# Reordering the kernel's head: split x load, bias copies on the scalar queue, first LayerNorm modulation shared by two engines, and new PSUM banks for the first two batches

A Trainium2 kernel in raw Bass, reviewed for correctness before it was run.

## The reference

~~~python
import numpy as np
import jax
import jax.numpy as jnp
def _softmax(x, axis=-1):
    return jax.nn.softmax(x, axis=axis)
def _gelu(x):
    return jax.nn.gelu(x, approximate=True)
def _silu(x):
    return jax.nn.silu(x)
def _sigmoid(x):
    return jax.nn.sigmoid(x)
def _layernorm(x, axis=-1, eps=1e-05):
    m = jnp.mean(x, axis=axis, keepdims=True)
    v = jnp.var(x, axis=axis, keepdims=True)
    return (x - m) / jnp.sqrt(v + eps)
def _scatter_add(tgt, idx, src, axis=0):
    return tgt.at[idx].add(src)
def _segment_sum(src, seg, n):
    return jax.ops.segment_sum(src, seg, n)
kernel_name = 'mk_adaln_d1_jaxref_r8_c9245c'
def setup_inputs(seed: int=0):
    np.random.seed(seed)
    _w = jnp.asarray
    def _L0_attn_setup():
        import jax, jax.numpy as jnp
        import numpy as np
        HEAD_NUM = 16
        ROPE_BASE = 10000.0
        def _rotate_half(x):
            x_even = x[..., ::2]
            x_odd = x[..., 1::2]
            return jnp.stack((-x_odd, x_even), axis=-1).reshape(x.shape)
        def _rope_cos_sin(seq_len, head_dim):
            half = head_dim // 2
            inv_freq = 1.0 / ROPE_BASE ** (jnp.arange(half, dtype=jnp.float32) / half)
            t = jnp.arange(seq_len, dtype=jnp.float32)
            freqs = t[:, None] * inv_freq[None, :]
            cos = jnp.repeat(jnp.cos(freqs), 2, axis=-1)
            sin = jnp.repeat(jnp.sin(freqs), 2, axis=-1)
            return (cos, sin)
        key = jax.random.key(seed)
        ks = jax.random.split(key, 9)
        B, S, H = (2, 256, 256)
        std = 1.0 / np.sqrt(H)
        return {'x': jax.random.normal(ks[0], (B, S, H), jnp.float32), 'Wq': jax.random.normal(ks[1], (H, H), jnp.float32) * std, 'bq': jax.random.normal(ks[2], (H,), jnp.float32) * std, 'Wk': jax.random.normal(ks[3], (H, H), jnp.float32) * std, 'bk': jax.random.normal(ks[4], (H,), jnp.float32) * std, 'Wv': jax.random.normal(ks[5], (H, H), jnp.float32) * std, 'bv': jax.random.normal(ks[6], (H,), jnp.float32) * std, 'Wo': jax.random.normal(ks[7], (H, H), jnp.float32) * std, 'bo': jax.random.normal(ks[8], (H,), jnp.float32) * std}
    _L0_attn_in = _L0_attn_setup()
    def _L0_ffn_setup():
        import jax, jax.numpy as jnp
        import numpy as np
        TOP_K = 8
        CAPACITY = 128
        key = jax.random.key(seed)
        k1, k2, k3, k4 = jax.random.split(key, 4)
        B, S, H, E, I = (2, 128, 256, 64, 96)
        hidden_states = jax.random.normal(k1, (B, S, H), dtype=jnp.float32)
        router_weight = jax.random.normal(k2, (E, H), dtype=jnp.float32) * 0.02
        gate_up_proj = jax.random.normal(k3, (E, H, 2 * I), dtype=jnp.float32) * 0.02
        down_proj = jax.random.normal(k4, (E, I, H), dtype=jnp.float32) * 0.02
        return {'hidden_states': hidden_states, 'router_weight': router_weight, 'gate_up_proj': gate_up_proj, 'down_proj': down_proj}
    _L0_ffn_in = _L0_ffn_setup()
    _L0_c = _w((lambda *s: np.random.randn(*s).astype(np.float32) * 0.05)(4, 256))
    _L0_wmod = _w((lambda *s: np.random.randn(*s).astype(np.float32) * 0.05)(256, 6 * 256) * 256 ** (-0.5))
    _d = {'L0_attn_x': _L0_attn_in['x'], 'L0_attn_Wq': _L0_attn_in['Wq'], 'L0_attn_bq': _L0_attn_in['bq'], 'L0_attn_Wk': _L0_attn_in['Wk'], 'L0_attn_bk': _L0_attn_in['bk'], 'L0_attn_Wv': _L0_attn_in['Wv'], 'L0_attn_bv': _L0_attn_in['bv'], 'L0_attn_Wo': _L0_attn_in['Wo'], 'L0_attn_bo': _L0_attn_in['bo'], 'L0_ffn_router_weight': _L0_ffn_in['router_weight'], 'L0_ffn_gate_up_proj': _L0_ffn_in['gate_up_proj'], 'L0_ffn_down_proj': _L0_ffn_in['down_proj'], 'L0_c': _L0_c, 'L0_wmod': _L0_wmod}
    _x0 = _d['L0_attn_x']
    _d['L0_attn_x'] = jax.random.normal(jax.random.fold_in(jax.random.key(seed), 1), (4, 256, 256), dtype=_x0.dtype)
    del _x0
    return _d
def reference(L0_attn_x, L0_attn_Wq, L0_attn_bq, L0_attn_Wk, L0_attn_bk, L0_attn_Wv, L0_attn_bv, L0_attn_Wo, L0_attn_bo, L0_ffn_router_weight, L0_ffn_gate_up_proj, L0_ffn_down_proj, L0_c, L0_wmod):
    def _L0_attn_ref(x, Wq, bq, Wk, bk, Wv, bv, Wo, bo):
        import jax, jax.numpy as jnp
        import numpy as np
        HEAD_NUM = 16
        ROPE_BASE = 10000.0
        def _rotate_half(x):
            x_even = x[..., ::2]
            x_odd = x[..., 1::2]
            return jnp.stack((-x_odd, x_even), axis=-1).reshape(x.shape)
        def _rope_cos_sin(seq_len, head_dim):
            half = head_dim // 2
            inv_freq = 1.0 / ROPE_BASE ** (jnp.arange(half, dtype=jnp.float32) / half)
            t = jnp.arange(seq_len, dtype=jnp.float32)
            freqs = t[:, None] * inv_freq[None, :]
            cos = jnp.repeat(jnp.cos(freqs), 2, axis=-1)
            sin = jnp.repeat(jnp.sin(freqs), 2, axis=-1)
            return (cos, sin)
        B, S, H = x.shape
        nh = HEAD_NUM
        d = H // nh
        scale = jnp.float32(np.sqrt(d))
        def proj(W, b):
            y = x @ W.T + b
            return y.reshape(B, S, nh, d).transpose(0, 2, 1, 3)
        Q = proj(Wq, bq)
        K = proj(Wk, bk)
        V = proj(Wv, bv)
        cos, sin = _rope_cos_sin(S, d)
        Q = Q * cos + _rotate_half(Q) * sin
        K = K * cos + _rotate_half(K) * sin
        scores = jnp.einsum('bhqd,bhkd->bhqk', Q, K) / scale
        causal = jnp.tril(jnp.ones((S, S), dtype=bool))
        scores = jnp.where(causal, scores, jnp.float32(-jnp.inf))
        attn = jax.nn.softmax(scores, axis=-1)
        out = jnp.einsum('bhqk,bhkd->bhqd', attn, V)
        out = out.transpose(0, 2, 1, 3).reshape(B, S, H)
        return out @ Wo.T + bo
    def _L0_ffn_ref(hidden_states, router_weight, gate_up_proj, down_proj):
        import jax, jax.numpy as jnp
        import numpy as np
        TOP_K = 8
        CAPACITY = 128
        B, S, H = hidden_states.shape
        E = router_weight.shape[0]
        K, C = (TOP_K, CAPACITY)
        x = hidden_states.reshape(-1, H)
        logits = x @ router_weight.T
        probs = jax.nn.softmax(logits, axis=-1)
        topw, topi = jax.lax.top_k(probs, K)
        topw = topw / jnp.sum(topw, axis=-1, keepdims=True)
        flat_e = topi.reshape(-1)
        oh = jax.nn.one_hot(flat_e, E, dtype=jnp.int32)
        pos = jnp.take_along_axis(jnp.cumsum(oh, axis=0), flat_e[:, None], axis=1)[:, 0] - 1
        x_rep = jnp.repeat(x, K, axis=0)
        xe = jnp.zeros((E, C, H), x.dtype).at[flat_e, pos].set(x_rep, mode='drop')
        gu = jnp.einsum('ech,ehf->ecf', xe, gate_up_proj)
        g, u = jnp.split(gu, 2, axis=-1)
        h = jax.nn.silu(g) * u
        ye = jnp.einsum('eci,eih->ech', h, down_proj)
        valid = pos < C
        y_flat = jnp.where(valid[:, None], ye[flat_e, jnp.minimum(pos, C - 1)], 0.0)
        y = jnp.sum(y_flat.reshape(-1, K, H) * topw.reshape(-1, K)[..., None], axis=1)
        return y.reshape(B, S, H)
    x = L0_attn_x
    mod = (_silu(L0_c) @ L0_wmod).reshape(L0_c.shape[0], 6, 1, -1)
    sa, ca, ga, sb, cb, gb = (mod[:, 0], mod[:, 1], mod[:, 2], mod[:, 3], mod[:, 4], mod[:, 5])
    ga = (2 * (ga >= 0) - 1) * jnp.maximum(jnp.abs(ga), 0.25)
    gb = (2 * (gb >= 0) - 1) * jnp.maximum(jnp.abs(gb), 0.25)
    h = _layernorm(x, axis=-1) * (1 + ca) + sa
    x = x + ga * _L0_attn_ref(h, L0_attn_Wq, L0_attn_bq, L0_attn_Wk, L0_attn_bk, L0_attn_Wv, L0_attn_bv, L0_attn_Wo, L0_attn_bo)
    h = _layernorm(x, axis=-1) * (1 + cb) + sb
    x = x + gb * _L0_ffn_ref(h, L0_ffn_router_weight, L0_ffn_gate_up_proj, L0_ffn_down_proj)
    return x
_drawn_inputs = setup_inputs
def setup_inputs(seed=0):
    import zlib
    import numpy as np
    out = dict(_drawn_inputs(seed))
    spreads = {}
    factors = {'L0_attn_bq': 8.0,
     'L0_attn_bk': 8.0,
     'L0_attn_bv': 3.63,
     'L0_attn_bo': 3.779,
     'L0_ffn_router_weight': 8.0,
     'L0_ffn_gate_up_proj': 8.0,
     'L0_ffn_down_proj': 8.0}
    for name, (base, spread) in spreads.items():
        noise = np.random.default_rng([zlib.crc32(name.encode()), seed]).standard_normal(out[name].shape)
        drawn = base * np.exp(spread * noise) if base else spread * noise
        out[name] = jnp.asarray(drawn.astype(out[name].dtype))
    for name, factor in factors.items():
        out[name] = (out[name] * factor).astype(out[name].dtype)
    return out
~~~

## The kernel before

This version passed the check below.

Parts that the change does not touch are left out, as marked.

~~~python
import concourse.bass as bass
from concourse import mybir
from contextlib import ExitStack
def adaln_moe_program(nc, x, wqkvT, bias, woT, routerT, gate_up, down, cond, wmod,
                      rope, consts, token_ids, token_row, out):
    FP32, BF16, FP16 = mybir.dt.float32, mybir.dt.bfloat16, mybir.dt.float16
    I32, U32, FP32R = mybir.dt.int32, mybir.dt.uint32, mybir.dt.float32r
    ACT, ALU, AX = mybir.ActivationFunctionType, mybir.AluOpType, mybir.AxisListType
    B, S, H = x.shape
    P = 128
    TPB = S // P
    HC = H // P
    NH = 16
    D = H // NH
    E, _, GU = gate_up.shape
    I = GU // 2
    K = 8
    CAP = 128
    TOK = B * S
    SLOTS = E * CAP
    ROW = H + 4
    NACC = 3
    RING = 16
    SPREAD = tuple(range(8, 58, 7))
    OWN = SPREAD + tuple(range(E - 4, E))
    ADDED = tuple(e for e in range(E) if e not in OWN)
    NADD = len(ADDED)
    NPICK = len(OWN)
    NSPREAD = len(SPREAD)
    QUARTER = TOK // 4
    LOW_BITS = 12
    CUTS = 4
    ACCROWS = TOK + CAP
    EW = HC * (GU + 1) + H
    EARLY = 32
    GRP = 8
    SCALE = 1.0 / float(D) ** 0.5
    EPS = 1e-5
    FAR = -3.0e38
    BIGSLOT = 2 * SLOTS
    BEHIND = (6, 7)
    SCATTERED = K * (B * TPB - 1) - len(BEHIND)
    slot_rows = nc.dram_tensor("slot_rows", [SLOTS, ROW], FP32, kind="Internal").ap()
    sums = [nc.dram_tensor(f"sum{a}", [ACCROWS, H], FP32, kind="Internal").ap() for a in range(NACC)]
    mod_dram = nc.dram_tensor("mod_rows", [B, 2 * H], FP32, kind="Internal").ap()
    ctx = ExitStack()
    with ctx:
        def sb(name, shape, dt=FP32):
            return ctx.enter_context(nc.sbuf_tensor(name, shape, dt))
        def sem(name):
            return ctx.enter_context(nc.semaphore(name))
# ... lines 52 to 62 left out
        NXE = 8
# ... lines 64 to 90 left out
        SC = TPB * S - P
# ... lines 92 to 112 left out
        AFTER_PV = 5
        AFTER_O = 8
        AFTER_RESIDUAL = 11
        AFTER_QK = 19
        ANYTIME = 28
# ... lines 118 to 167 left out
        sel = early([TPB, E], BF16)
        seen = early([TPB + 1, E], BF16)
        code = early([2, TPB, E])
        code8 = sb("code8", [P, TPB, K])
        slot_idx = sb("slot_idx", [P, TPB, K], U32)
        bank = [ctx.enter_context(nc.psum_tensor(f"bank{i}", [P, 512], FP32)) for i in range(8)]
        bank16 = [b[:, :].bitcast(FP16) for b in bank]
        bankb = [b[:, :].bitcast(BF16) for b in bank]
        s_c = sem("consts_loaded")
        s_rt = sem("rope_and_tokens_loaded")
        s_m = sem("wmod_loaded")
        s_x0 = sem("first_x_loaded")
        s_x = sem("x_loaded")
        s_w2 = sem("wo_and_router_loaded")
        s_w = sem("attn_weights_loaded")
        s_bias = sem("bias_loaded")
        s_b3 = sem("bias3_moved")
        s_md = sem("mod_stored")
        s_mb = sem("mod_broadcast")
        s_ew = sem("early_experts_loaded")
        s_lw = [sem(f"late_experts_loaded{n}") for n in range(5)]
        s_fill = sem("slots_filled")
        s_zero = sem("zero_row_ready")
        vch = sem("vector_chain")
        ach = sem("scalar_chain")
# ... lines 193 to 311 left out
        ALL = range(TPB)
# ... lines 313 to 325 left out
        def wait_rows_free(eng, b):
            eng.wait_ge(g_free, (1, 2, 1, 3)[b] if isinstance(b, int) else b + 1)
        def router_column(k, e0, e1):
            c = k * (GU + 1) + GU
# ... lines 330 to 344 left out
                eng.sem_clear(chain)
                n[0] = 0
            return link, clear
        @block.sync
        def _(sp):
            wm = wmod.rearrange("(k p) n -> p k n", p=P)
            xr = x.rearrange("b (t p) h -> p (b t) h", p=P)
            sp.dma_start(x_sb[:, 0:TPB, :], xr[:, 0:TPB, :]).then_inc(s_x0, 16)
            sp.dma_start(wmod_sb[:, :, 0:2 * H], wm[:, :, 0:2 * H]).then_inc(s_m0, 16)
            sp.dma_start(cst[:, :], consts).then_inc(s_c, 16)
            sp.dma_start(wqkv_sb, wqkvT.rearrange("(k p) n -> p k n", p=P)).then_inc(s_w, 16)
            sp.dma_start(rope_sb[:, :, :, :], rope.rearrange("(t p) a d -> p t a d", p=P)).then_inc(s_rt, 16)
            sp.dma_start(tok[:, :], token_ids).then_inc(s_rt, 16)
            sp.dma_start(x_sb[:, TPB:, :], xr[:, TPB:, :]).then_inc(s_x, 16)
            sp.wait_ge(g_bias, 1)
            for third in range(3):
                sp.dma_start(bias3[third:third + 1, :].rearrange("c (k n) -> c k n", n=P),
                             bias_p[:, third, :]).then_inc(s_b3, 16)
            sp.dma_start(wmod_sb[:, :, 2 * H:], wm[:, :, 2 * H:]).then_inc(s_m, 16)
            sp.dma_start(wo_sb, woT.rearrange("(k p) n -> p k n", p=P)).then_inc(s_w2, 16)
            sp.dma_start(router_sb[:, :, :], routerT.rearrange("(k p) n -> p k n", p=P)).then_inc(s_w2, 16)
            def load_experts(e0, n, s):
                some = bass.ds(e0, n)
                for k in range(HC):
                    sp.dma_start(expert_w[:, some, k * (GU + 1):k * (GU + 1) + GU],
                                 gate_up[some, k * P:(k + 1) * P, :].rearrange("e p f -> p e f")).then_inc(s, 16)
                sp.dma_start(expert_w[0:I, some, HC * (GU + 1):EW],
                             down[some, :, :].rearrange("e i h -> i e h")).then_inc(s, 16)
            sp.wait_ge(s_zero, 1)
            def fill_slots(n):
# ... lines 375 to 434 left out
            for b in range(B):
                sp.wait_ge(v_out, b + 1)
                sp.dma_start(out[b].rearrange("(t p) h -> p t h", p=P), x_sb[:, bass.ts(b, TPB), :]).then_inc(s_out, 16)
            sp.wait_ge(s_out, 16 * B)
        @block.gpsimd
        def _(pool):
# ... lines 441 to 447 left out
            link(nc.gpsimd.tensor_tensor(bias_f[:, 0, :], bias_f[:, 1, :], bias_p[:, 1, :], ALU.subtract))
            nc.gpsimd.tensor_copy(bias_p[:, 2, :], bias_f[:, 0, :]).then_inc(g_bias, 1)
            link(nc.gpsimd.memset(zero_row[:, :], 0.0))
            pool.wait_ge(s_rt, 32)
# ... lines 452 to 458 left out
            fresh_rows(0).then_inc(g_free, 1)
            pool.wait_ge(v_xn, 1)
            nc.gpsimd.memset(kz[:, :, :].bitcast(FP32), 0.0)
            pool.wait_ge(s_c, 16)
            nc.gpsimd.tensor_copy(ident16, ident)
            nc.gpsimd.memset(v_aug, 0.0).then_inc(g_zv, 1)
            pool.wait_ge(g_zv, 1)
            nc.gpsimd.memset(v_aug[:, :, :, D:D + 1], 1.0)
            nc.gpsimd.tensor_copy(identb, ident)
            nc.gpsimd.tensor_copy(maskb, cst[:, P:2 * P]).then_inc(g_csts, 1)
            nc.gpsimd.tensor_copy(maskTb, cst[:, 2 * P:3 * P])
            nc.gpsimd.tensor_copy(prefixb, cst[:, 3 * P:4 * P])
            nc.gpsimd.tensor_copy(pickb[:, :, :], cst[:, 4 * P:4 * P + NH, None].broadcast_to([P, NH, P])).then_inc(g_csts, 1)
            pool.wait_ge(a_mod, 1)
            pool.wait_ge(v_modT, 1)
            gate, sign, size = mod_rows[:, 1, :], mod_rows[:, 2, :], mod_rows[:, 0, :]
            link(nc.gpsimd.tensor_scalar(sign, gate, 0.0, 2.0, ALU.is_ge, ALU.mult))
            link(nc.gpsimd.tensor_scalar(sign, sign, 1.0, None, ALU.subtract))
            link(nc.gpsimd.tensor_tensor(size, gate, sign, ALU.mult))
            link(nc.gpsimd.tensor_scalar(size, size, 0.25, None, ALU.max))
            nc.gpsimd.tensor_tensor(gate, size, sign, ALU.mult).then_inc(g_gate, 1)
            pool.wait_ge(s_w2, 32)
            for k in range(HC):
                nc.gpsimd.tensor_copy(router_column(k, 0, EARLY), router_entries(k, 0, EARLY)).then_inc(g_rcol, 1)
            pool.wait_ge(s_fill, 16 * (8 + NACC))
# ... lines 484 to 516 left out
            def scatter(b):
# ... lines 518 to 520 left out
                if b < B - 2:
                    pool.wait_ge(v_slot, TPB * (b + 1))
                    nc.gpsimd.tensor_copy(sent_idx[:, b, :, :], idx[:, :, :])
                    nc.gpsimd.tensor_copy(sent[:, b, :, :], src[:, :, :]).then_inc(g_sent, 1)
                    pool.wait_ge(g_sent, b + 1)
                    src, idx = sent[:, b, :, :], sent_idx[:, b, :, :]
                for t in range(TPB):
                    pool.wait_ge(v_slot, TPB * b + t + 1)
                    for k in range(K):
# ... lines 530 to 533 left out
                        pool.indirect_dma_start(
                            slot_rows, bass.IndirectOffsetOnAxis(ap=idx[:, t, k:k + 1], axis=0),
                            src[:, t, :], None, bounds_check=last_slot,
                            oob_is_err=False).then_inc(g_scat, 16)
                        if b < B - 2 and (t, k) == (0, 0):
                            fresh_rows((1, B - 1)[b]).then_inc(g_free, 1)
            def scatter_last(t, k, signal):
                pool.indirect_dma_start(
                    slot_rows, bass.IndirectOffsetOnAxis(ap=slots_of(B - 1)[:, t, k:k + 1], axis=0),
                    rows_of(B - 1)[:, t, :], None, bounds_check=last_slot, oob_is_err=False).then_inc(signal, 16)
            for b in range(B - 1):
                scatter(b)
# ... lines 546 to 557 left out
            def add_expert(i, e):
# ... lines 559 to 561 left out
                if adds_before(i, a):
                    pool.wait_ge(added[a], 16 * adds_before(i, a))
                    pool.indirect_dma_start(sums[a], where, ye_ring[i % RING], None,
                                            compute_op=ALU.add).then_inc(added[a], 16)
                else:
                    pool.indirect_dma_start(sums[a], where, ye_ring[i % RING], None).then_inc(added[a], 16)
            for i, e in enumerate(ADDED):
                add_expert(i, e)
        @block.scalar
        def _(act):
            link, clear = linker(act, ach)
            nc.scalar.dma_start(condT[:, 0, :, :], cond).then_inc(s_ct, 16)
            nc.scalar.dma_start(bias_f[:, 0, :], bias).then_inc(s_bias, 16)
            act.wait_ge(s_ct, 16)
            nc.scalar.activation(condT[:, 1, :, :], condT[:, 0, :, :], ACT.Tanh, scale=0.5).then_inc(a_tanh, 1)
            nc.scalar.preload_act_table_set("natural_log_exp_and_others")
            def rstd_guess(rs):
                link(nc.scalar.activation(rs[:, 1, :], rs[:, 0, :], ACT.Ln))
                return nc.scalar.activation(rs[:, 2, :], rs[:, 1, :], ACT.Exp, scale=-0.5)
            act.wait_ge(v_var1, 1)
            rstd_guess(rs1[:, :, 0:TPB]).then_inc(a_rs1, 1)
            act.wait_ge(v_modT, 1)
            def front(it):
                act.wait_ge(p_xnT, it + 1)
                for k in range(HC):
                    nc.scalar.activation(h1T[:, k, :], bank[3][:, k * S:(k + 1) * S], ACT.Identity,
                                         bias=modT[:, k, bass.ts(it, 1)], scale=modT[:, 2 + k, bass.ts(it, 1)]).then_inc(a_h1T, 1)
            def high(it, t):
                act.wait_ge(v_rope, TPB * it + t + 1)
                nc.scalar.activation(q_split[:, t, :, 0:2, :], rope_part(t, 0), ACT.Copy).then_inc(a_hi, 1)
                nc.scalar.activation(k_split[:, t, :, 0::2, :], rope_part(t, 1), ACT.Copy).then_inc(a_hi, 1)
            def softmax(b, it):
                n = 0
                for g in range(4):
                    if g >= 2:
                        act.wait_ge(p_pv, 4 * b + g - 1)
                    for part in range(3):
                        act.wait_ge(p_s2, 12 * b + n + 1)
                        dst = probT[:, g % 2, part * 512:(part + 1) * 512]
                        nc.scalar.activation(dst, bank[4 + n % 3][:, :], ACT.Exp, scale=SCALE).then_inc(a_exp, 1)
                        n += 1
                    if it is not None and g in (1, 2):
                        high(it, g - 1)
                    if g >= 2:
                        half = g - 2
                        act.wait_ge(p_pv, 4 * b + 2 * half + 2)
                        nc.scalar.activation(att_sb[:, half, :], bank[7][:, :], ACT.Copy).then_inc(a_att, 1)
            def v_copy(it):
                act.wait_ge(p_v, TPB * (it + 1))
                nc.scalar.activation(v_aug[:, :, :, 0:D], bank[3][:, :].rearrange("p (t h d) -> p t h d", t=TPB, h=NH),
                                     ACT.Copy).then_inc(a_vaug, 1)
            def k_copy(it, t):
                act.wait_ge(p_qkT, 4 * it + 2 * t + 2)
                src = bank16[(0, 3)[t]].rearrange("p (g q) -> p g q", q=P)
                for half in range(2):
                    r = slice(64 * half, 64 * half + 64)
                    nc.scalar.activation(kz[r, half::2, t * P:(t + 1) * P], src[r, :, :], ACT.Copy).then_inc(a_kT, 1)
            def att_copy(ts, n, alt):
                act.wait_ge(p_attT, n)
                q = slice(ts[0] * P, (ts[-1] + 1) * P)
                nc.scalar.activation(attT[:, :, q], back_bank("attT", alt)[:, :].rearrange("p (k q) -> p k q", k=HC)[:, :, q],
                                     ACT.Copy).then_inc(a_attT, 1)
            def rstd(ts, n):
                act.wait_ge(v_x2, n)
                rstd_guess(rs2[:, :, tiles(ts)]).then_inc(a_rs2, 1)
            def h2_normalise(b, ts, n):
                act.wait_ge(v_nm, n)
                for t in ts:
                    nc.scalar.activation(r2[:, t, :], x_sb[:, TPB * b + t, :], ACT.Identity, bias=rs2[:, 1, t:t + 1],
                                         scale=rs2[:, 3, t:t + 1]).then_inc(a_xn2, 1)
            def h2_copy(b, ts, n, alt):
# ... lines 633 to 638 left out
            def rows_copy(b, ts, n, alt):
                act.wait_ge(p_rows, n)
                wait_rows_free(act, b)
                src = back_bank("h2T", alt)[:, :].rearrange("p (t h) -> p t h", t=TPB)
                nc.scalar.activation(rows_of(b)[:, tiles(ts), 0:H], src[:, tiles(ts), :], ACT.Copy).then_inc(a_rows, 1)
            def exp_sums(b, ts, n):
                act.wait_ge(v_top, n)
# ... lines 646 to 648 left out
            def negs(it):
                act.wait_ge(p_negT, it + 1)
                nc.scalar.activation(negT, bankb[0][:, 0:S], ACT.Copy).then_inc(a_negT, 1)
            def statistics(n0, n1):
                for n in range(n0, n1):
                    link(nc.scalar.activation(dump[:, n % TPB, :], x_sb[:, n, :], ACT.Identity, scale=1.0 / H,
                                              accum_out=mv1[:, n, 0:1]))
                link(nc.scalar.activation(neg_mean[:, n0:n1], mv1[:, n0:n1, 0], ACT.Copy, scale=-1.0 / float(H) ** 0.5))
                for n in range(n0, n1):
                    last = nc.scalar.activation(dump[:, n % TPB, :], x_sb[:, n, :], ACT.Square, scale=1.0 / float(H) ** 0.5,
                                                bias=neg_mean[:, n:n + 1], accum_out=mv1[:, n, 1:2])
                    if n < n1 - 1:
                        link(last)
                last.then_inc(a_stat, 1)
            front(0)
            act.wait_ge(s_x, 16)
            statistics(TPB, 2 * TPB)
            high(0, 0)
            high(0, 1)
            act.wait_ge(v_var1, 2)
            rstd_guess(rs1[:, :, TPB:2 * TPB]).then_inc(a_rs1, 1)
            act.wait_ge(g_csts, 1)
            v_copy(0)
            act.wait_ge(p_mod, 1)
            nc.scalar.activation(mod_rows[:, 1, :], bank[7][:, 0:P], ACT.Copy).then_inc(a_mod, 1)
            nc.scalar.activation(mod_rows[:, 3, :], bank[7][:, P:2 * P], ACT.Identity, bias=plus_one[:, :],
                                 scale=1.0).then_inc(a_mod, 1)
            k_copy(0, 0)
            k_copy(0, 1)
            front(1)
            statistics(2 * TPB, 3 * TPB)
            statistics(3 * TPB, B * TPB)
            negs(0)
            act.wait_ge(v_var1, 3)
            rstd_guess(rs1[:, :, 2 * TPB:]).then_inc(a_rs1, 1)
            def last_exp(n):
                if n >= 3:
                    act.wait_ge(p_pv, 4 * (B - 1) + (n - 2 if n < 8 else 5 + (n - 7) // 2))
                act.wait_ge(p_s2, 12 * (B - 1) + n + 1)
                nc.scalar.activation(probs_last(n), bank[1 + n % 2 if n < 4 else 4 + n % 3][:, :], ACT.Exp,
                                     scale=SCALE).then_inc(a_exp, 1)
            def last_att_copy(t):
# ... lines 691 to 782 left out
        def _(pe):
            mm = nc.tensor.matmul
            def keep_warm(n, idle=bank[0]):
                for _ in range(n):
                    mm(idle[:, :], onesb, onesb[:, None, :].broadcast_to([P, 4, P]), start=True, stop=True)
            def mod_rows_of(dst, columns):
                for k in range(HC):
                    for j, n in enumerate(columns):
                        last = mm(dst[32 * j:32 * j + 32, :], silu32[:, k, :], wmod_sb[:, k, n * P:(n + 1) * P],
                                  start=k == 0, stop=k == HC - 1, skip_group_check=True)
                return last
            pe.wait_ge(v_ones, 1)
            keep_warm(13)
            pe.wait_ge(v_silu, 1)
            pe.wait_ge(s_m0, 16)
            mod_rows_of(bank[4][:, 0:P], (0, 1, 2, 3)).then_inc(p_front, 1)
            pe.wait_ge(s_c, 16)
            def front(it):
                if not isinstance(it, int) or it > 0:
                    pe.wait_ge(a_kT, 2 * TPB * it)
                pe.wait_ge(v_xn, it + 1)
                for t in range(TPB):
                    for k in range(HC):
                        last = nc.tensor.transpose(bank[3][:, k * S + t * P:k * S + (t + 1) * P],
                                                   xn[:, t, k * P:(k + 1) * P], ident)
                last.then_inc(p_xnT, 1)
            def qkv(it, t, what=(0, 1)):
                pe.wait_ge(a_h1T, HC * (it + 1))
                for n in what:
                    dst, c0, c1 = ((bank[1 + t][:, :], 0, 2 * H), (bank[3][:, t * H:(t + 1) * H], 2 * H, 3 * H))[n]
                    for k in range(HC):
                        mm(dst, h1T[:, k, t * P:(t + 1) * P], wqkv_sb[:, k, c0:c1], start=k == 0, stop=False)
                    if isinstance(it, int) and it == 0 and t == 0:
                        pe.wait_ge(s_b3, 48)
                    mm(dst, ones3, bias3[:, c0:c1], start=False, stop=True).then_inc((p_qkv, p_v)[n], 1)
            def split_transposes(it, t):
                pe.wait_ge(v_split, TPB * it + t + 1)
                if t == 1:
                    pe.wait_ge(a_vaug, it + 1)
                for src, bk in ((q_split, (1, 2)[t]), (k_split, (0, 3)[t])):
                    flat = src[:, t, :, :, :].rearrange("p h a c -> p (h a c)")
                    for g in range(NH // 2):
                        last = nc.tensor.transpose(bank16[bk][:, g * P:(g + 1) * P], flat[:, g * P:(g + 1) * P], ident16)
                    last.then_inc(p_qkT, 1)
            def scores_for_max(it, n0, n1, b):
                for n in range(n0, n1):
                    g, i0, nh, qt = chunks[n]
                    if n in (0, 4):
                        pe.wait_ge(v_qT, TPB * it + qt + 1)
                        pe.wait_ge(a_kT, 2 * (TPB * it + qt + 1))
                    heads = groups[g][i0:i0 + nh]
                    bk = bank[4 + n % 3]
                    if n >= 3:
                        pe.wait_ge(v_max, 12 * it + n - 2)
                    w = (qt + 1) * P
                    view = bk[:, 0:len(heads) * w].rearrange("p (h k) -> p h k", k=w)
                    mm(view[:, :, w - P:w], identb, maskb[:, None, :].broadcast_to([P, len(heads), P]),
                       start=True, stop=False, skip_group_check=True)
                    for i, h in enumerate(heads):
                        last = mm(view[:, i, :], qT[:, h // 2, qt * P:(qt + 1) * P], kz[:, h, 0:w],
# ... lines 843 to 979 left out
            def last_values(t, g):
                pe.wait_ge(a_exp, 12 * (B - 1) + (g + 1 if t == 0 else 2 * g + 6))
                for kt in range(t + 1):
                    slot = probs_last(g if t == 0 else 4 + 2 * g + kt)
# ... lines 984 to 999 left out
            def last_round():
# ... lines 1001 to 1026 left out
                last_values(0, 1)
                scores_for_max(it, 10, 11, b)
                last_values(0, 2)
                scores_for_max(it, 11, 12, b)
                last_values(0, 3)
                last_att_transposes(0)
                last_neg_transposes(1)
            front(0)
            pe.wait_ge(v_front, 1)
            nc.tensor.transpose(bank[4][:, P:2 * P], mod_rows[:, 0, :], ident).then_inc(p_modT, 1)
            keep_warm(4)
            pe.wait_ge(s_w, 16)
            qkv(0, 0, (0,))
            qkv(0, 1, (0,))
            qkv(0, 0, (1,))
            qkv(0, 1, (1,))
            pe.wait_ge(s_m, 16)
            mod_rows_of(bank[7][:, 0:P], (10, 11, 4, 5))
            mod_rows_of(bank[7][:, P:2 * P], (6, 7, 8, 9)).then_inc(p_mod, 1)
            keep_warm(2)
            pe.wait_ge(g_csts, 1)
            split_transposes(0, 0)
            pe.wait_ge(a_mod, 2)
            nc.tensor.transpose(bank[7][:, 2 * P:3 * P], mod_rows[:, 3, :], ident).then_inc(p_modR, 1)
            split_transposes(0, 1)
            keep_warm(3, bank[5])
            scores_for_max(0, 0, 3, None)
            front(1)
            scores_for_max(0, 3, 6, None)
            qkv(1, 0, (0,))
            scores_for_max(0, 6, 9, None)
            qkv(1, 0, (1,))
            scores_for_max(0, 9, 12, None)
            qkv(1, 1, (0,))
            pe.wait_ge(g_csts, 2)
            neg_transposes(0)
            qkv(1, 1, (1,))
            pe.wait_ge(s_w2, 32)
            pe.wait_ge(v_mod, 1)
            with pe.Fori(1, B - 1) as it:
                one_round(it)
            last_round()
            pe.wait_ge(a_negT, B + 1)
            last_scores(4)
            last_scores(5)
            last_scores(6)
            out_transposes(B - 1, (0,), 1)
            last_values(1, 0)
            last_scores(7)
            last_scores(8)
            o_proj((0,), B, 0)
# ... lines 1078 to 1101 left out
            def expert_steps(i, j, first, last_):
# ... lines 1103 to 1121 left out
                if not (first and j < 2) and not (last_ and j > 1):
                    q = (j - 2) % GRP
                    pe.wait_ge(v_hid, s - 1)
                    if not (first and j < 4):
                        pe.wait_ge(a_hidT, s - 3)
                    nc.tensor.transpose(bank[4 + q % 2][0:I, 0:CAP], hid[:, q % 2, :], ident).then_inc(p_hidT, 1)
                if not (first and j < 3):
                    q = (j - 3) % GRP
# ... lines 1130 to 1132 left out
                    mm(bank[6 + q % 2][:, 0:H], hidT[:, q % 2, :], expert_w[0:I, s - 3, HC * (GU + 1):EW],
                       start=True, stop=True).then_inc(p_ye, 1)
            for j in range(GRP):
                expert_steps(0, j, True, False)
# ... lines 1137 to 1146 left out
            for j in range(3):
                expert_steps(E // GRP, j, False, True)
            def late_products(b, n, ready=True):
                if not ready:
                    pe.wait_ge(v_pick, 4 * n + 4)
# ... lines 1152 to 1183 left out
        def _(dve):
            link, clear = linker(dve, vch)
            V = nc.vector
# ... lines 1187 to 1194 left out
            link(V.scalar_tensor_tensor(condT[:, 2, :, :], condT[:, 1, :, :], 1.0, condT[:, 0, :, :], ALU.add, ALU.mult))
            V.tensor_scalar(silu32[:, :, 0:B], condT[:, 2, :, :], 0.5, None, ALU.mult).then_inc(v_silu, 1)
            def statistics(n0, n1):
                for n in range(n0, n1):
                    link(V.bn_stats(stats[:, n, :], x_sb[:, n, :]))
                for n in range(n0, n1):
                    link(V.bn_aggr(mv1[:, n, :], stats[:, n, :]))
                V.tensor_scalar(rs1[:, 0, n0:n1], mv1[:, n0:n1, 1], EPS, None, ALU.add).then_inc(v_var1, 1)
            def refine(rs):
                link(V.scalar_tensor_tensor(rs[:, 1, :], rs[:, 2, :], -0.5, rs[:, 2, :], ALU.mult, ALU.mult))
# ... lines 1205 to 1210 left out
            def modulation_front():
                dve.wait_ge(p_front, 1)
                V.tensor_scalar(mod_rows[:, 0, :], bank[4][:, 0:P], plus_one[:, :], None, ALU.add).then_inc(v_front, 1)
                dve.wait_ge(p_modT, 1)
                V.tensor_copy(modT[:, :, :], bank[4][:, P:2 * P].rearrange("p (n r) -> p n r", r=32)[:, :, 0:B]
                              ).then_inc(v_modT, 1)
            def modulation_columns():
                dve.wait_ge(p_modR, 1)
                V.tensor_copy(modT2[:, :, :], bank[7][:, 2 * P:3 * P].rearrange("p (n r) -> p n r", r=32)[:, :, 0:B]
                              ).then_inc(v_mod, 1)
            def normalise(it):
                for t in range(TPB):
# ... lines 1223 to 1227 left out
                    else:
                        link(ins)
            def rope_tile(it, t):
                dve.wait_ge(p_qkv, TPB * it + t + 1)
                qk = bank[1 + t][:, :]
                pairs = qk.rearrange("p (m i two) -> p m i two", i=D // 2, two=2)
# ... lines 1234 to 1239 left out
                for o in range(2):
                    link(V.tensor_tensor(r2[:, :, :, o], pairs[:, :, :, 1 - o],
                                         sin[:, None, :, o].broadcast_to([P, heads, D // 2]), ALU.mult))
                V.tensor_tensor(rope1[:, t, :], rope1[:, t, :], rope2, ALU.add).then_inc(v_rope, 1)
                dve.wait_ge(v_rope, TPB * it + t + 1)
            def low(it, t):
                dve.wait_ge(a_hi, 2 * (TPB * it + t + 1))
                link(V.tensor_tensor(q_split[:, t, :, 2:4, :], rope_part(t, 0), q_split[:, t, :, 0:2, :], ALU.subtract))
                V.tensor_tensor(k_split[:, t, :, 1::2, :], rope_part(t, 1), k_split[:, t, :, 0::2, :],
                                ALU.subtract).then_inc(v_split, 1)
            def q_copy(it, t):
                dve.wait_ge(p_qkT, 4 * it + 2 * t + 1)
                src = bank16[(1, 2)[t]].rearrange("p (g q) -> p g q", q=P)
                V.tensor_copy(qT[:, :, t * P:(t + 1) * P], src).then_inc(v_qT, 1)
            def maxima(it, n0, n1):
                for n in range(n0, n1):
                    g, i0, nh, qt = chunks[n]
# ... lines 1257 to 1260 left out
                    h0 = par + 8 * half + 2 * i0
                    V.tensor_reduce(rmax[:, qt, h0:h0 + 2 * nh - 1:2], src, AX.X, ALU.max).then_inc(v_max, 1)
            def split_maxima(it, ts=range(TPB)):
                dve.wait_ge(v_max, 12 * it + (12 if ts[-1] else 4))
                a = slice(ts[0], ts[-1] + 1)
                link(V.tensor_scalar(negr[:, a, :], rmax[:, a, :], -1.0, None, ALU.mult))
                link(V.tensor_copy(neg2[:, a, 0, :], negr[:, a, :]))
                V.tensor_tensor(neg2[:, a, 1, :], negr[:, a, :], neg2[:, a, 0, :], ALU.subtract).then_inc(v_neg, 1)
            def attention_out(b, ts, banks):
                for t in ts:
# ... lines 1271 to 1274 left out
                    V.tensor_tensor(dst, src[:, :, 0:D].rearrange("p (par m) d -> p par m d", par=2),
                                    rden[:, t, :].rearrange("p (par m o) -> p par m o", par=2, o=1).broadcast_to([P, 2, NH // 2, D]),
                                    ALU.mult).then_inc(v_att, 1)
            def residual(b, ts, n, alt):
                dve.wait_ge(p_o, n)
# ... lines 1280 to 1287 left out
                for t in ts:
                    link(V.bn_aggr(mv2[:, t, :], stats[:, t, :]))
                V.tensor_scalar(rs2[:, 0, for_all], mv2[:, for_all, 1], EPS, None, ALU.add).then_inc(v_x2, 1)
            def residual_by_tile(b, n, banks):
                dve.wait_ge(s_mb, 48)
# ... lines 1293 to 1300 left out
                for t in ALL:
                    link(V.bn_aggr(mv2[:, t, :], stats[:, t, :]))
                V.tensor_scalar(rs2[:, 0, :], mv2[:, :, 1], EPS, None, ALU.add).then_inc(v_x2, 1)
            def finish_rstd(ts, n):
                a = tiles(ts)
                dve.wait_ge(a_rs2, n)
                refine(rs2[:, :, a])
                V.scalar_tensor_tensor(rs2[:, 1, a], mv2[:, a, 0], -1.0, rs2[:, 3, a], ALU.mult, ALU.mult).then_inc(v_nm, 1)
            def picks(b, ts, n, alt):
                a = tiles(ts)
# ... lines 1311 to 1324 left out
                last.then_inc(v_sel, 1)
                V.tensor_scalar(rows_of(b)[:, a, H:H + 1], top8[:, a, 0:1], -1.0, None, ALU.mult).then_inc(v_top, 1)
                dve.wait_ge(v_sel, n)
                if ts == (0,):
# ... lines 1329 to 1331 left out
            def slots(b, ts, n, alt):
# ... lines 1333 to 1335 left out
                link(V.scalar_tensor_tensor(code[:, 0, a, :], rank, -1.0, code[:, 1, a, :], ALU.mult, ALU.add))
                V.scalar_tensor_tensor(code[:, 0, a, :], rank, float(CAP), code[:, 0, a, :], ALU.is_le, ALU.mult).then_inc(v_rank, 1)
                dve.wait_ge(v_rank, n + 1)
                if len(ts) == TPB:
# ... lines 1340 to 1344 left out
                for t in ts:
                    V.tensor_scalar(slots_of(b)[:, t, :], code8[:, t, :], -1.0, float(BIGSLOT), ALU.mult, ALU.add).then_inc(v_slot, 1)
            def n_chain():
                return chain_count[0]
# ... lines 1349 to 1351 left out
                chain_count[0] += 1
                plain_link(ins)
            def clear():
                chain_count[0] = 0
                plain_clear()
            def mrow(b, ts):
                ga = last_ga if isinstance(b, int) and b == B - 1 else gaB[:, bass.ts(b, 1), :]
                return ga.broadcast_to([P, len(ts), H])
            def variance(n0, n1):
                V.tensor_scalar(rs1[:, 0, n0:n1], mv1[:, n0:n1, 1], EPS, None, ALU.add).then_inc(v_var1, 1)
            normalise(0)
            modulation_front()
            dve.wait_ge(s_c, 16)
            dve.wait_ge(s_rt, 32)
            rope_tile(0, 0)
            rope_tile(0, 1)
            dve.wait_ge(a_stat, 1)
            variance(TPB, 2 * TPB)
            low(0, 0)
            low(0, 1)
            q_copy(0, 0)
            dve.wait_ge(a_rs1, 2)
            refine(rs1[:, :, TPB:2 * TPB])
            normalise(1)
            q_copy(0, 1)
            maxima(0, 0, 12)
            split_maxima(0)
            modulation_columns()
            dve.wait_ge(a_stat, 3)
            variance(2 * TPB, B * TPB)
            dve.wait_ge(a_rs1, 3)
            refine(rs1[:, :, 2 * TPB:])
            def one_round(it):
                b = it - 1
                rope_tile(it, 0)
                rope_tile(it, 1)
                low(it, 0)
                low(it, 1)
                normalise(it + 1)
                q_copy(it, 0)
                attention_out(b, ALL, (4, 5))
                q_copy(it, 1)
                maxima(it, 0, 2)
                residual_by_tile(b, it, (2, 0))
                maxima(it, 2, 3)
                finish_rstd(ALL, it)
                maxima(it, 3, 9)
# ... lines 1399 to 1440 left out
            def expert_steps(s):
# ... lines 1442 to 1446 left out
                if not (first and j < 1) and not (last_ and j > 0):
# ... lines 1448 to 1453 left out
                    V.scalar_tensor_tensor(hid[:, q % 2, :], hid0[:, q % 2, :], 0.5, gu[:, I:GU],
                                           ALU.mult, ALU.mult).then_inc(v_hid, 1)
                if not (first and j < 3):
                    e, q = s - 3, (j - 3) % GRP
# ... lines 1458 to 1467 left out
                    V.tensor_scalar(dst, bank[6 + q % 2][:, 0:H], gatew[:, q:q + 1], meta[:, 1, e:e + 1],
                                    ALU.mult, ALU.mult).then_inc(v_ye, 1)
            def token_of_slot(n):
                e = OWN[n]
# ... lines 1472 to 1541 left out
def kernel(**inputs):
# ... lines 1543 to 1547 left out
    B, S, H = a["attn_x"].shape
    D, P, E, CAP = 16, 128, a["ffn_router_weight"].shape[0], 128
# ... lines 1550 to 1583 left out
    args = [nc.dram_tensor(f"in_{n}", v.shape, mybir.dt.from_np(v.dtype), kind="ExternalInput").ap()
            for n, v in arrays.items()]
    args.append(nc.dram_tensor("out_y", (B, S, H), mybir.dt.float32, kind="ExternalOutput").ap())
# ... lines 1587 to 1590 left out
~~~

## The change

The change shortens the pipeline fill before the first attention round. The second batch of x gets its own load and semaphore, so VectorE can compute its statistics early, and the bias copies move to ScalarE's DMA queue so that the sync queue no longer stalls. Batch 0's modulated activations are produced half by ScalarE and half by VectorE from two banks. Batch 1's transposes go to bank 5 and the second key tile to bank 7, so batch 1's projections can fill TensorE's waits in place of warm-up matmuls.

~~~diff
--- before.py
+++ after.py
@@ -176,8 +176,9 @@
         s_c = sem("consts_loaded")
         s_rt = sem("rope_and_tokens_loaded")
         s_m = sem("wmod_loaded")
         s_x0 = sem("first_x_loaded")
+        s_x1 = sem("second_x_loaded")
         s_x = sem("x_loaded")
         s_w2 = sem("wo_and_router_loaded")
         s_w = sem("attn_weights_loaded")
         s_bias = sem("bias_loaded")
@@ -353,14 +354,11 @@
             sp.dma_start(wmod_sb[:, :, 0:2 * H], wm[:, :, 0:2 * H]).then_inc(s_m0, 16)
             sp.dma_start(cst[:, :], consts).then_inc(s_c, 16)
             sp.dma_start(wqkv_sb, wqkvT.rearrange("(k p) n -> p k n", p=P)).then_inc(s_w, 16)
             sp.dma_start(rope_sb[:, :, :, :], rope.rearrange("(t p) a d -> p t a d", p=P)).then_inc(s_rt, 16)
+            sp.dma_start(x_sb[:, TPB:2 * TPB, :], xr[:, TPB:2 * TPB, :]).then_inc(s_x1, 16)
             sp.dma_start(tok[:, :], token_ids).then_inc(s_rt, 16)
-            sp.dma_start(x_sb[:, TPB:, :], xr[:, TPB:, :]).then_inc(s_x, 16)
-            sp.wait_ge(g_bias, 1)
-            for third in range(3):
-                sp.dma_start(bias3[third:third + 1, :].rearrange("c (k n) -> c k n", n=P),
-                             bias_p[:, third, :]).then_inc(s_b3, 16)
+            sp.dma_start(x_sb[:, 2 * TPB:, :], xr[:, 2 * TPB:, :]).then_inc(s_x, 16)
             sp.dma_start(wmod_sb[:, :, 2 * H:], wm[:, :, 2 * H:]).then_inc(s_m, 16)
             sp.dma_start(wo_sb, woT.rearrange("(k p) n -> p k n", p=P)).then_inc(s_w2, 16)
             sp.dma_start(router_sb[:, :, :], routerT.rearrange("(k p) n -> p k n", p=P)).then_inc(s_w2, 16)
             def load_experts(e0, n, s):
@@ -467,8 +465,9 @@
             nc.gpsimd.tensor_copy(identb, ident)
             nc.gpsimd.tensor_copy(maskb, cst[:, P:2 * P]).then_inc(g_csts, 1)
             nc.gpsimd.tensor_copy(maskTb, cst[:, 2 * P:3 * P])
             nc.gpsimd.tensor_copy(prefixb, cst[:, 3 * P:4 * P])
+            pool.wait_ge(v_split, 1)
             nc.gpsimd.tensor_copy(pickb[:, :, :], cst[:, 4 * P:4 * P + NH, None].broadcast_to([P, NH, P])).then_inc(g_csts, 1)
             pool.wait_ge(a_mod, 1)
             pool.wait_ge(v_modT, 1)
             gate, sign, size = mod_rows[:, 1, :], mod_rows[:, 2, :], mod_rows[:, 0, :]
@@ -579,13 +578,18 @@
                 link(nc.scalar.activation(rs[:, 1, :], rs[:, 0, :], ACT.Ln))
                 return nc.scalar.activation(rs[:, 2, :], rs[:, 1, :], ACT.Exp, scale=-0.5)
             act.wait_ge(v_var1, 1)
             rstd_guess(rs1[:, :, 0:TPB]).then_inc(a_rs1, 1)
+            act.wait_ge(g_bias, 1)
+            for third in range(3):
+                nc.scalar.dma_start(bias3[third:third + 1, :].rearrange("c (k n) -> c k n", n=P),
+                                    bias_p[:, third, :]).then_inc(s_b3, 16)
             act.wait_ge(v_modT, 1)
             def front(it):
                 act.wait_ge(p_xnT, it + 1)
-                for k in range(HC):
-                    nc.scalar.activation(h1T[:, k, :], bank[3][:, k * S:(k + 1) * S], ACT.Identity,
+                src = bank[5] if isinstance(it, int) and it == 1 else bank[3]
+                for k in range(1 if isinstance(it, int) and it == 0 else HC):
+                    nc.scalar.activation(h1T[:, k, :], src[:, k * S:(k + 1) * S], ACT.Identity,
                                          bias=modT[:, k, bass.ts(it, 1)], scale=modT[:, 2 + k, bass.ts(it, 1)]).then_inc(a_h1T, 1)
             def high(it, t):
                 act.wait_ge(v_rope, TPB * it + t + 1)
                 nc.scalar.activation(q_split[:, t, :, 0:2, :], rope_part(t, 0), ACT.Copy).then_inc(a_hi, 1)
@@ -609,12 +613,13 @@
             def v_copy(it):
                 act.wait_ge(p_v, TPB * (it + 1))
                 nc.scalar.activation(v_aug[:, :, :, 0:D], bank[3][:, :].rearrange("p (t h d) -> p t h d", t=TPB, h=NH),
                                      ACT.Copy).then_inc(a_vaug, 1)
-            def k_copy(it, t):
+            def k_copy(it, t, halves=(0, 1)):
                 act.wait_ge(p_qkT, 4 * it + 2 * t + 2)
-                src = bank16[(0, 3)[t]].rearrange("p (g q) -> p g q", q=P)
-                for half in range(2):
+                in_head = isinstance(it, int) and it == 0
+                src = bank16[(0, 7 if in_head else 3)[t]].rearrange("p (g q) -> p g q", q=P)
+                for half in halves:
                     r = slice(64 * half, 64 * half + 64)
                     nc.scalar.activation(kz[r, half::2, t * P:(t + 1) * P], src[r, :, :], ACT.Copy).then_inc(a_kT, 1)
             def att_copy(ts, n, alt):
                 act.wait_ge(p_attT, n)
@@ -660,23 +665,23 @@
                     if n < n1 - 1:
                         link(last)
                 last.then_inc(a_stat, 1)
             front(0)
-            act.wait_ge(s_x, 16)
-            statistics(TPB, 2 * TPB)
-            high(0, 0)
-            high(0, 1)
             act.wait_ge(v_var1, 2)
             rstd_guess(rs1[:, :, TPB:2 * TPB]).then_inc(a_rs1, 1)
+            high(0, 0)
             act.wait_ge(g_csts, 1)
             v_copy(0)
+            front(1)
             act.wait_ge(p_mod, 1)
             nc.scalar.activation(mod_rows[:, 1, :], bank[7][:, 0:P], ACT.Copy).then_inc(a_mod, 1)
             nc.scalar.activation(mod_rows[:, 3, :], bank[7][:, P:2 * P], ACT.Identity, bias=plus_one[:, :],
                                  scale=1.0).then_inc(a_mod, 1)
-            k_copy(0, 0)
+            k_copy(0, 0, (0,))
+            high(0, 1)
+            k_copy(0, 0, (1,))
             k_copy(0, 1)
-            front(1)
+            act.wait_ge(s_x, 16)
             statistics(2 * TPB, 3 * TPB)
             statistics(3 * TPB, B * TPB)
             negs(0)
             act.wait_ge(v_var1, 3)
@@ -797,14 +802,15 @@
             pe.wait_ge(s_m0, 16)
             mod_rows_of(bank[4][:, 0:P], (0, 1, 2, 3)).then_inc(p_front, 1)
             pe.wait_ge(s_c, 16)
             def front(it):
-                if not isinstance(it, int) or it > 0:
+                if not isinstance(it, int):
                     pe.wait_ge(a_kT, 2 * TPB * it)
                 pe.wait_ge(v_xn, it + 1)
                 for t in range(TPB):
                     for k in range(HC):
-                        last = nc.tensor.transpose(bank[3][:, k * S + t * P:k * S + (t + 1) * P],
+                        dst = bank[5] if isinstance(it, int) and (it == 1 or (it == 0 and k == 1)) else bank[3]
+                        last = nc.tensor.transpose(dst[:, k * S + t * P:k * S + (t + 1) * P],
                                                    xn[:, t, k * P:(k + 1) * P], ident)
                 last.then_inc(p_xnT, 1)
             def qkv(it, t, what=(0, 1)):
                 pe.wait_ge(a_h1T, HC * (it + 1))
@@ -814,13 +820,19 @@
                         mm(dst, h1T[:, k, t * P:(t + 1) * P], wqkv_sb[:, k, c0:c1], start=k == 0, stop=False)
                     if isinstance(it, int) and it == 0 and t == 0:
                         pe.wait_ge(s_b3, 48)
                     mm(dst, ones3, bias3[:, c0:c1], start=False, stop=True).then_inc((p_qkv, p_v)[n], 1)
+            def qk_half(it, t, k):
+                pe.wait_ge(a_h1T, HC * (it + 1))
+                mm(bank[1 + t][:, :], h1T[:, k, t * P:(t + 1) * P], wqkv_sb[:, k, 0:2 * H], start=k == 0, stop=False)
+                if k == HC - 1:
+                    mm(bank[1 + t][:, :], ones3, bias3[:, 0:2 * H], start=False, stop=True).then_inc(p_qkv, 1)
             def split_transposes(it, t):
                 pe.wait_ge(v_split, TPB * it + t + 1)
+                in_head = isinstance(it, int) and it == 0
                 if t == 1:
-                    pe.wait_ge(a_vaug, it + 1)
-                for src, bk in ((q_split, (1, 2)[t]), (k_split, (0, 3)[t])):
+                    pe.wait_ge(v_mod if in_head else a_vaug, it + 1)
+                for src, bk in ((q_split, (1, 2)[t]), (k_split, (0, 7 if in_head else 3)[t])):
                     flat = src[:, t, :, :, :].rearrange("p h a c -> p (h a c)")
                     for g in range(NH // 2):
                         last = nc.tensor.transpose(bank16[bk][:, g * P:(g + 1) * P], flat[:, g * P:(g + 1) * P], ident16)
                     last.then_inc(p_qkT, 1)
@@ -1039,31 +1051,34 @@
             qkv(0, 0, (0,))
             qkv(0, 1, (0,))
             qkv(0, 0, (1,))
             qkv(0, 1, (1,))
+            front(1)
             pe.wait_ge(s_m, 16)
             mod_rows_of(bank[7][:, 0:P], (10, 11, 4, 5))
             mod_rows_of(bank[7][:, P:2 * P], (6, 7, 8, 9)).then_inc(p_mod, 1)
-            keep_warm(2)
             pe.wait_ge(g_csts, 1)
             split_transposes(0, 0)
+            pe.wait_ge(a_vaug, 1)
+            qkv(1, 0, (1,))
+            qkv(1, 1, (1,))
             pe.wait_ge(a_mod, 2)
             nc.tensor.transpose(bank[7][:, 2 * P:3 * P], mod_rows[:, 3, :], ident).then_inc(p_modR, 1)
+            scores_for_max(0, 0, 3, None)
             split_transposes(0, 1)
-            keep_warm(3, bank[5])
-            scores_for_max(0, 0, 3, None)
-            front(1)
-            scores_for_max(0, 3, 6, None)
-            qkv(1, 0, (0,))
+            scores_for_max(0, 3, 4, None)
+            pe.wait_ge(v_qT, 1)
+            qk_half(1, 0, 0)
+            scores_for_max(0, 4, 6, None)
+            qk_half(1, 0, 1)
             scores_for_max(0, 6, 9, None)
-            qkv(1, 0, (1,))
+            pe.wait_ge(v_qT, 2)
+            qk_half(1, 1, 0)
             scores_for_max(0, 9, 12, None)
-            qkv(1, 1, (0,))
+            qk_half(1, 1, 1)
             pe.wait_ge(g_csts, 2)
             neg_transposes(0)
-            qkv(1, 1, (1,))
             pe.wait_ge(s_w2, 32)
-            pe.wait_ge(v_mod, 1)
             with pe.Fori(1, B - 1) as it:
                 one_round(it)
             last_round()
             pe.wait_ge(a_negT, B + 1)
@@ -1360,25 +1375,29 @@
             def variance(n0, n1):
                 V.tensor_scalar(rs1[:, 0, n0:n1], mv1[:, n0:n1, 1], EPS, None, ALU.add).then_inc(v_var1, 1)
             normalise(0)
             modulation_front()
+            dve.wait_ge(v_modT, 1)
+            V.tensor_scalar(h1T[:, 1, :], bank[5][:, S:2 * S], modT[:, 3, 0:1], modT[:, 1, 0:1], ALU.mult,
+                            ALU.add).then_inc(a_h1T, 1)
+            dve.wait_ge(s_x1, 16)
+            statistics(TPB, 2 * TPB)
             dve.wait_ge(s_c, 16)
             dve.wait_ge(s_rt, 32)
             rope_tile(0, 0)
-            rope_tile(0, 1)
-            dve.wait_ge(a_stat, 1)
-            variance(TPB, 2 * TPB)
-            low(0, 0)
-            low(0, 1)
-            q_copy(0, 0)
             dve.wait_ge(a_rs1, 2)
             refine(rs1[:, :, TPB:2 * TPB])
             normalise(1)
+            low(0, 0)
+            rope_tile(0, 1)
+            q_copy(0, 0)
+            low(0, 1)
+            modulation_columns()
+            maxima(0, 0, 1)
             q_copy(0, 1)
-            maxima(0, 0, 12)
+            maxima(0, 1, 12)
             split_maxima(0)
-            modulation_columns()
-            dve.wait_ge(a_stat, 3)
+            dve.wait_ge(a_stat, 2)
             variance(2 * TPB, B * TPB)
             dve.wait_ge(a_rs1, 3)
             refine(rs1[:, :, 2 * TPB:])
             def one_round(it):
~~~

## The check

The check is the build for the chip, then a run in the instruction-level simulator with its race detector on. The run must end, and the outputs must be finite and agree with the reference within bounds. The ways it can end:

A. it passes
B. a data race: two accesses to the same memory (SBUF, PSUM or DRAM) that nothing orders, a PSUM bank conflict among them
C. a semaphore race: a wait that different increments can meet, or an increment or clear that is not ordered with a wait and can change what the wait sees
D. deadlock or hang: instructions wait on each other for ever, whether the build finds the cycle, the simulator stops, or the run times out
E. NaN or inf turns up in an output or on the way
F. wrong values: finite, but they differ from the reference by more than the check allows
G. a read of memory that was never written or still holds another tile's data, or an access out of bounds
H. the build refuses the kernel: no space, an operand or instruction that the hardware rules do not allow, or a check of the builder such as low-precision accumulation
I. the chip stops the program with an error

## The review, before the run

**Two engines incrementing `a_h1T` (highest risk).**
- ScalarE's `front(0)` now adds 1 for k=0, and VectorE's new `tensor_scalar` adds 1 for k=1. The two are unordered.
- PE's first wait is `HC * (0 + 1)` = 2. ScalarE's next increments are in `front(1)`, behind `p_xnT` ≥ 2.
- PE raises `p_xnT` to 2 only after all four `qkv(0, …)` calls, each behind `a_h1T` ≥ 2. Only that pair can meet the wait. `front(1)` then brings the count to 4, as `qkv(1, …)` and `qk_half` need.
- The same chain orders the rewriting of `h1T` after its batch 0 readers and after VectorE's write.

**PSUM banks.**
- Bank 5: `front(0)` writes columns 256–511. VectorE reads exactly those after `p_modT`, which follows in PE order. `front(1)` overwrites after `a_h1T` ≥ 2, and score chunk 1 after `a_h1T` ≥ 4.
- Bank 3: ScalarE reads the k=0 half, then V of batch 0 is written. `v_copy(0)` reads it, and V of batch 1 follows `pe.wait_ge(a_vaug, 1)`. Nothing else in the head writes it, so dropping the `a_kT` wait from `front(1)` is sound.
- Bank 7: modulation rows are released by `a_mod` ≥ 2 and the transpose by `v_mod` ≥ 1. Key tile 1 is then written, and `k_copy(0, 1)` reads it. PE passes `a_kT` ≥ 4 at chunk 4, before any loop use.
- Banks 1 and 2: `qk_half` starts after `v_qT` ≥ 1 and ≥ 2. Each group stays open across score chunks, but those use banks 4–6, so their `start=True` cannot clear its bits. The PSUM page of the Trainium skill confines that clearing to one bank.
- Bank 0: `neg_transposes(0)` follows `a_kT` ≥ 4.

**Deadlock.**
- VectorE: `rope_tile(0, 0)` needs `p_qkv` 1. `normalise(1)` needs `a_rs1` 2, which ScalarE supplies after `v_var1` 2 from VectorE's earlier statistics.
- PE's `front(1)` then gets `v_xn` 2. `low(0, 0)` needs only `high(0, 0)`, which precedes ScalarE's `g_csts` wait.
- `high(0, 1)` follows `k_copy(0, 0, (0,))`, which needs `p_qkT` 2. PE reaches that without `v_rope` 2.
- `a_kT` 2 releases chunks 0–2, which need no `v_max`. Tile 1 needs `v_split` 2 and `v_mod` 1. Chunk 3 needs `v_max` 1 from `maxima(0, 0, 1)`, placed before `q_copy(0, 1)`. No cycle.
- Pool's new `v_split` wait delays `g_csts` 2, which PE needs much later, and holds everything behind it on Pool.

**Counts.**
- `v_var1` reaches 1, 2, 3, and so does `a_rs1`.
- `a_stat` now ends at 2, and VectorE waits for 2.
- `p_qkv` and `p_v` both reach 4, `p_qkT` 4 and `a_kT` 4 before the loop. The loop expects the same values as before.
- `s_b3` is still awaited at its total of 48, and `s_rt` at 32.

**Loads.** VectorE waits for `s_x1` before touching batch 1. Batches 2 and 3 reach it through ScalarE's `s_x` wait and `a_stat`. `xn` is rewritten after `p_qkv` 1, which follows `front(0)` on PE.

**Integer guards.** Special cases need a Python int of 0 or 1, except that PE's `front` skips its `a_kT` wait for any Python int. Loop indices are not ints, and the last round's int is 3. The shown `normalise(it + 1)` in `one_round` puts `front(2)` and `front(3)` inside the loop.

**Numerics.** VectorE uses `modT[:, 3, 0:1]` as scale and `modT[:, 1, 0:1]` as offset, matching ScalarE's `2 + k` and `k`. Two roundings replace a fused one, which is fp32 noise with a very small chance of changing an expert choice.

**Least trust.** VectorE's `statistics(TPB, 2 * TPB)` indexes `stats[:, 2, :]` and `stats[:, 3, :]`, and the declaration is not shown. If it held only `TPB` entries, the build would refuse. The function takes general `n0, n1` and indexes by global tile, which suggests `B * TPB` entries. The shared `a_h1T` comes second, should the detector dislike two incrementing engines.

Chances: A 80%, B 4%, C 5%, D 2%, E 1%, F 2%, G 1%, H 4%, I 1%.

Forecast: A.

## The result

The version passed the check. It also gave the right result on a Trainium2 chip.

## Which parts matter

Each of these was run through the same check:

- the change without its part at lines 818 to 1065 (from `def split_transposes(it, t):`) of the kernel before: deadlocked ("DeadlockException: Deadlock detected! / simulate(): machine quiescent with 32 timeline(s) still parked — deadlock: /   core 0 I-2099: parked on DeviceAcquire { device: Engine { engine: PE, component: WAIT_STAGE }, role: OTHER, parts: DeviceParts { mask: 65535, mode: 0 } }")
- the change without its part at lines 1364 to 1380 (from `dve.wait_ge(s_c, 16)`) of the kernel before: deadlocked ("DeadlockException: Deadlock detected! / simulate(): machine quiescent with 51 timeline(s) still parked — deadlock: /   core 0 I-2044: parked on DeviceAcquire { device: Engine { engine: PE, component: WAIT_STAGE }, role: OTHER, parts: DeviceParts { mask: 65535, mode: 0 } }")

## Why

It holds because every new sharing of a bank or semaphore has a wait, and no engine meets a wait ahead of the work that would release it. The two runs with a part left out show how tightly the engines' orders and counts are coupled.

**PE's part left out.** ScalarE keeps `front(1)` ahead of the two copies that raise `a_mod`, and that `front(1)` waits for `p_xnT` 2. In the old PE order, `pe.wait_ge(a_mod, 2)` stands before `front(1)`, the only source of `p_xnT` 2. PE waits for ScalarE's later copies, and ScalarE waits for PE's later transposes. The run deadlocked. The full change moves PE's `front(1)` up, right after `qkv(0, 1, (1,))`.

**VectorE's part left out.** Taking the hunk as a whole, VectorE's `a_h1T` increment goes too. ScalarE's `front(0)` now gives only 1, and PE's first `qkv` waits for 2. VectorE stands at `rope_tile(0, 0)`, waiting for `p_qkv` 1. ScalarE stands at `act.wait_ge(v_var1, 2)`, which VectorE raises only after that rope tile. The three wait in a ring, and the run deadlocked. In the full change VectorE writes `h1T[:, 1, :]` and takes its statistics before the rope tile.

**`a_h1T` with two writers.** The first wait needs 2, and only ScalarE's k=0 and VectorE's k=1 can supply it. The next increments need `p_xnT` 2, which PE raises after all of batch 0's `qkv` calls. The race detector accepted this. Had PE's `front(1)` stood before those calls, its wait for `v_xn` 2 would have closed a ring with VectorE, whose `rope_tile(0, 0)` stands ahead of `normalise(1)` and waits for `p_qkv` 1 (not run).

**Banks 3 and 5 in `front(0)`.** ScalarE and VectorE now read the transposes at about the same time. The k=1 half goes to bank 5, so they read different banks. The PSUM page of the Trainium skill says that even two readers of one bank and quadrant collide, so leaving both halves in bank 3 would have risked that (not run).

**The scalars in `modT`.** VectorE writes `modT` and then uses its columns as scalars. `dve.wait_ge(v_modT, 1)` orders the two. The skill's VectorE page reports stale reads when such a wait is missing.

**Bank 5 later.** `front(1)` writes it after `a_h1T` 2. Score chunk 1 writes it after PE has passed `a_h1T` 4 in `qkv(1, 0, (1,))`. Chunk 0's wait for `a_kT` 2 stands behind ScalarE's read as well, since ScalarE's `front(1)` precedes `k_copy(0, 0, (0,))` and `k_copy(0, 0, (1,))` in its own order.

**Bank 7.** Key tile 1 fills all 2 KiB: 8 transposes of 128 fp16 values. It therefore covers the columns that `modulation_columns()` reads, and the `v_mod` wait in `split_transposes(0, 1)` orders them. This also forces `modulation_columns()` ahead of `q_copy(0, 1)` on VectorE. In its old place after `split_maxima(0)`, VectorE would wait at `q_copy(0, 1)` for `p_qkT` 3, while PE waited for `v_mod` (not run).

**Counts.** ScalarE's statistics now raise `a_stat` twice, and VectorE waits for 2. Left at 3, that wait would never end (not run).

The evidence does not settle the single bank waits, since none was removed alone. The tool text names no semaphore, so the two rings are read from the code. The bodies of both engines' rounds are partly left out, so the banks' hand-over into the loop rests on the pass.

## On a chip

A simulator pass does not show how the engines overlap in real time. By the PSUM page of the Trainium skill, two engines on one bank and quadrant at once raise an error and mostly corrupt data, and how much depends on that overlap. The version did give the right result on a Trainium2 chip, but nothing shown says over how many runs.

## The review in hindsight

The forecast was right. The deciding step was the deadlock walk, which placed each wait in code order on each engine: "PE's `front(1)` then gets `v_xn` 2" and "`high(0, 1)` follows `k_copy(0, 0, (0,))`". The two runs with a part left out support checking this, since each deadlocked once one engine's part was left out; in VectorE's case that also removed its `a_h1T` increment, so that run does not test the order alone.

The `a_h1T` argument was also sound: it showed that "Only that pair can meet the wait", which closes the semaphore race. Both doubts it left, the extent of `stats` and a shared semaphore, were closed by the pass.

One gap is real. The review ordered the writes and reads of banks 3 and 5 but never asked whether ScalarE and VectorE might read one bank at once. Sending the k=1 transposes to bank 5 is what keeps them apart, and a full check of bank conflicts should have said so. It also passed over the `v_modT` wait, which guards VectorE's read of its own output.

## What to carry to other kernels

When one engine's instruction order changes, list each engine's waits and increments in order again and look for a ring; here, leaving out either PE's or VectorE's part deadlocked, the second also taking an increment away. When an engine takes over part of another's work, check that the increments still sum to each wait, and that no later increment can meet a wait in place of one that it counts. When two engines come to read PSUM at the same time, check that they use different banks or quadrants, since reads collide too.
